# A change to a kernel

A Trainium2 kernel in raw Bass. Each change is traced through the code before it is run; then its result is given, and at the end why.

## The inputs

From the reference program:

~~~python
kernel_name = 'mk_conv_attn_hybrid_d4_conv_nchw1024_r4_a5df83'
~~~

The reference program's inputs, by name, type and shape:

~~~text
x: float32 [4, 256, 16, 16]
L0_conv_w1: float32 [64, 256, 1, 1]
L0_conv_gn1_scale: float32 [64]
L0_conv_gn1_bias: float32 [64]
L0_conv_w_off: float32 [27, 64, 3, 3]
L0_conv_b_off: float32 [27]
L0_conv_w2: float32 [64, 64, 3, 3]
L0_conv_gn2_scale: float32 [64]
L0_conv_gn2_bias: float32 [64]
L0_conv_w3: float32 [256, 64, 1, 1]
L0_conv_gn3_scale: float32 [256]
L0_conv_gn3_bias: float32 [256]
L1_conv_in_proj_w: float32 [768, 256]
L1_conv_in_proj_b: float32 [768]
L1_conv_dw_w: float32 [256, 1, 3]
L1_conv_dw_b: float32 [256]
L1_conv_dbc_w: float32 [34, 256]
L1_conv_dbc_b: float32 [34]
L1_conv_A_log: float32 [2, 8]
L1_conv_Dparam: float32 [2]
L1_conv_mobius: float32 [2, 4]
L1_conv_out_proj_w: float32 [256, 256]
L1_conv_out_proj_b: float32 [256]
L2_attn_w_qkv: float32 [256, 768]
L2_attn_w_proj: float32 [256, 256]
L2_attn_b_proj: float32 [256]
L2_ffn_gate_w: float32 [8, 256]
L2_ffn_w1: float32 [8, 512, 256]
L2_ffn_w2: float32 [8, 256, 512]
L2_ffn_w3: float32 [8, 512, 256]
L3_attn_Wq: float32 [256, 256]
L3_attn_Wk: float32 [256, 256]
L3_attn_Wv: float32 [256, 256]
L3_attn_Wo: float32 [256, 256]
L3_attn_bo: float32 [256]
L3_ffn_Wg: float32 [256, 8]
L3_ffn_W1: float32 [8, 256, 1024]
L3_ffn_W2: float32 [8, 256, 1024]
L3_ffn_W3: float32 [8, 1024, 256]
~~~

## The kernel

This version passes the check below. Parts that the changes do not touch are left out, as marked.

~~~python
from contextlib import ExitStack
import numpy as np
import concourse.bass as bass
from concourse import mybir
F32 = mybir.dt.float32
BF16 = mybir.dt.bfloat16
I32 = mybir.dt.int32
U32 = mybir.dt.uint32
ACT = mybir.ActivationFunctionType
ALU = mybir.AluOpType
AX_X = mybir.AxisListType.X
P = 128
B, C, HW = 4, 256, 16
# ... lines 14 to 24 left out
HALF = P // 2
MAXBLK = ((2 * TOK + E * (HALF - 1)) // HALF + 1) // 2
BANK = 512
class GroupNorm:
    def __init__(self, name, sb, sem, parts, cols, eps):
# ... lines 30 to 32 left out
        self.square = sb(f"{name}_square", [parts, cols])
# ... lines 34 to 46 left out
    def partition_moments(self, dve):
# ... lines 48 to 52 left out
        dve.tensor_tensor(self.square[:], self.moments[:, :, 0], self.moments[:, :, 0],
                          ALU.mult).then_inc(self.s_moments, 1)
        dve.wait_ge(self.s_moments, 2)
        dve.tensor_tensor(self.moments[:, :, 1], self.moments[:, :, 1], self.square[:],
# ... lines 57 to 61 left out
    def variance(self, dve, psum):
# ... lines 63 to 65 left out
        dve.tensor_tensor(self.square[:], self.group[:, :, 0], self.group[:, :, 0],
                          ALU.mult).then_inc(self.s_var, 1)
        dve.wait_ge(self.s_var, 2)
        dve.scalar_tensor_tensor(self.var[:], self.group[:, :, 1], self.eps, self.square[:],
# ... lines 70 to 107 left out
        self.before = take(NT, N)
# ... lines 109 to 184 left out
def deformable_conv(nc, sem, sbuf, psum, k):
    with ExitStack() as ctx:
# ... lines 187 to 250 left out
        def _(sp):
# ... lines 252 to 254 left out
            for dst, src in ((pair, k.dram["pair"]), (gn64, k.dram["gn64"]), (w_off, k.dram["w_off"]), (b_off, k.dram["b_off"]),
                             (grid, k.dram["grid"]), (iota, k.dram["iota"]), (w2, k.dram["w2"]), (k.ident_sb, k.dram["ident"]),
# ... lines 257 to 272 left out
        def _(dve):
# ... lines 274 to 349 left out
            xs = x[:].rearrange("p t b n -> p (t b) n")
            for i in range(CT * B):
                dve.scalar_tensor_tensor(pre[:, i, :], psum[:, i // 2, (i % 2) * N:(i % 2) * N + N],
                                         g3.scale[:, i:i + 1], xs[:, i, :], ALU.mult, ALU.add).then_inc(s_pre, 1)
# ... lines 354 to 418 left out
        def _(pe):
# ... lines 420 to 460 left out
            for b in range(B):
                for j in range(BANKS):
# ... lines 463 to 470 left out
                    for a in range(GROUP):
                        s, tap = (GROUP * j + a) // TAPS, (GROUP * j + a) % TAPS
                        for t in range(NT):
                            last = pe.transpose(psum[:, J % 4, a * N + P * t:a * N + P * t + P],
                                                weights[:, b % 2, t, tap, P * s:P * s + P], k.ident_sb[:])
# ... lines 476 to 489 left out
def selective_scan(nc, sem, sbuf, psum, k):
# ... lines 491 to 493 left out
    with ExitStack() as ctx:
# ... lines 495 to 506 left out
        xs = sb("xs", [P, CT, B, N + 2])
# ... lines 508 to 572 left out
        PAIRS = HEADS * B // 2
# ... lines 574 to 587 left out
        def _(pool):
            pool.memset(xs[:, :, :, 0:1], 0.0).then_inc(s_zero, 1)
            pool.memset(xs[:, :, :, N + 1:N + 2], 0.0).then_inc(s_zero, 1)
# ... lines 591 to 606 left out
        def _(dve):
# ... lines 608 to 611 left out
            for t in range(CT):
                dve.wait_ge(s_silu, t + 1)
                dve.wait_ge(s_zero, 2)
                dve.tensor_scalar(conv[:, t], xs[:, t, :, 0:N], dw[:, t, 0:1], dw[:, t, 3:4], ALU.mult, ALU.add).then_inc(s_cv, 1)
                dve.wait_ge(s_cv, 3 * t + 1)
                dve.scalar_tensor_tensor(conv[:, t], xs[:, t, :, 1:N + 1], dw[:, t, 1:2], conv[:, t],
                                         ALU.mult, ALU.add).then_inc(s_cv, 1)
                dve.wait_ge(s_cv, 3 * t + 2)
                dve.scalar_tensor_tensor(conv[:, t], xs[:, t, :, 2:N + 2], dw[:, t, 2:3], conv[:, t],
# ... lines 621 to 721 left out
        def _(act):
            act.wait_ge(s_w_in, 16 * 3)
            act.activation(warm[:], b_in[:], ACT.Silu)
            def silu_in(i):
                act.wait_ge(s_in, i + 1)
                source = psum[:, BANKS_IN[i]:BANKS_IN[i] + 2, :].rearrange("p a n -> p (a n)")
                if i < CT:
                    target = xs[:, i, :, 1:N + 1]
# ... lines 730 to 783 left out
        def _(pe):
            for h in range(HEADS):
                for r in range(NT):
                    for t in range(NT):
                        last = pe.transpose(psum[:, 4 + h, N * r + P * t:N * r + P * t + P],
                                            order[:, h, t, P * r:P * r + P], k.ident_sb[:])
# ... lines 790 to 811 left out
            for i in range(TT // 2):
                for a in range(2):
                    for t in range(CT):
                        last = pe.transpose(psum[:, i, C * a + P * t:C * a + P * t + P],
                                            xf[:, t, P * (2 * i + a):P * (2 * i + a) + P], k.ident_sb[:])
# ... lines 817 to 842 left out
            def sum_states(i):
# ... lines 844 to 847 left out
                pe.matmul(psum[:, 6 + pair % 2, :], k.ident_sb[:], prod[:, i % DEEP, :],
                          start=(s == 0), stop=(s == S - 1)).then_inc(s_acc, 1)
            def spread(i, row, bank, done):
                h, half = i // S // 2, i // S % 2
                pe.matmul(psum[:, bank + i % 2, :], select[:, row * S + i % S, :],
# ... lines 853 to 872 left out
            for i in range(TT // 2):
                for a in range(2):
                    for t in range(CT):
                        last = pe.transpose(psum[:, i, C * a + P * t:C * a + P * t + P],
                                            k.x1[:, t].rearrange("p b n -> p (b n)")[:, P * (2 * i + a):P * (2 * i + a) + P],
                                            k.ident_sb[:])
                last.then_inc(s_x1t, 1)
            pe.wait_ge(s_ys, PAIRS)
            for i in range(TT // 2):
                pe.wait_ge(s_x1o, i + 1)
                for a in range(2):
                    for h in range(HEADS):
                        last = pe.transpose(psum[:, i, C * a + P * h:C * a + P * h + P],
                                            y_scan[:, h, P * (2 * i + a):P * (2 * i + a) + P], k.ident_sb[:])
# ... lines 887 to 944 left out
def square_identity(pe, k, bank, times):
    for _ in range(times):
        pe.matmul(bank[:, 0:P], k.ident_sb[:], k.ident_sb[:], start=True, stop=True)
# ... lines 948 to 971 left out
def attention(nc, sem, sbuf, psum, k, w, causal, tag, prefetch):
    with ExitStack() as ctx:
# ... lines 974 to 1222 left out
        def _(pe):
            def turn_image(i):
                pe.wait_ge(ln.s_out, 2 * i + 2)
                for t in range(CT):
                    for a in range(2):
                        last = pe.transpose(psum[:, 4 + i, N * t + P * a:N * t + P * a + P],
                                            normed[:, 2 * i + a, P * t:P * t + P], k.ident_sb[:])
# ... lines 1230 to 1283 left out
            def turn_maxima(g, taken):
# ... lines 1285 to 1287 left out
                for t in range(NT):
                    last = pe.transpose(psum[0:GROUP, 0, P * t:P * t + P], maxima[:, g, t, :], k.ident_sb[:])
# ... lines 1290 to 1325 left out
            def turn_contexts(g):
                pe.wait_ge(s_raw, g + 1)
                for a in range(NT):
                    for j in range(NT):
                        last = pe.transpose(psum[:, 6 + g % 2, N * a + P * j:N * a + P * j + P],
                                            raw[:, g % 2, N * j + P * a:N * j + P * a + P], k.ident_sb[:])
                last.then_inc(s_ct, 1)
            def turn_back(g):
                pe.wait_ge(s_div, g + 1)
                for a in range(NT):
                    last = pe.transpose(psum[:, 6 + g % 2, P * a:P * a + P], ctx_t[:, g % 2, a, :], k.ident_sb[:])
# ... lines 1337 to 1377 left out
CHUNK = 512
CHUNK_COLS = 2 * CT * CHUNK + CHUNK // P * C
RING_CHUNKS = 6
PAIRED = (MAXBLK + 1) // 2 * 2
HALVES = TOK // HALF
# ... lines 1383 to 1388 left out
def experts_ffn(nc, sem, sbuf, psum, k, w, chunks, s_loaded, tag, finish=None):
    RING_EXPERTS = RING_CHUNKS // chunks
    with ExitStack() as ctx:
# ... lines 1392 to 1399 left out
        earlier = sb("earlier", [P, 2, P], BF16)
# ... lines 1401 to 1439 left out
        xs = sb("xs", [P, 2, C])
        x_t = sb("x_t", [P, 2, CT, P])
        silu = sb("silu", [P, 2, CHUNK])
        gated = sb("gated", [P, 2, CHUNK])
# ... lines 1444 to 1470 left out
        s_g = sm("gated")
# ... lines 1472 to 1481 left out
        X_BANK, Y_BANK, G_BANK = 7, 6, 4
        block = ctx.enter_context(nc.Block())
        PAIRS = MAXBLK // 2 - 1
# ... lines 1485 to 1512 left out
        def _(pool):
# ... lines 1514 to 1521 left out
            def load_x(j, odd, turned=None):
# ... lines 1523 to 1526 left out
                pool.nop(nofuse=True)
                pool.indirect_dma_start(out=xs[:, odd, :], out_offset=None, in_=k.rows_in,
                                        in_offset=bass.IndirectOffsetOnAxis(ap=from_now[:, odd:odd + 1], axis=0)
                                        ).then_inc(s_x[odd], 16)
            def store_y(j, odd):
# ... lines 1532 to 1534 left out
                pool.nop(nofuse=True)
# ... lines 1536 to 1553 left out
        def _(dve):
# ... lines 1555 to 1593 left out
            step(dve.tensor_scalar(base[:], base[:], float(HALF), None, ALU.mult))
# ... lines 1595 to 1634 left out
            def gate(q, b):
                dve.wait_ge(s_up, 2 * q + 2)
                dve.wait_ge(s_si, q + 1)
                dve.tensor_tensor(gated[:, b, :], silu[:, b, :], psum[:, 2 * b + 1, :], ALU.mult).then_inc(s_g, 1)
            def take_x(j, b):
                dve.wait_ge(s_xt, j + 1)
                dve.tensor_copy(x_t[:, b].rearrange("p t n -> p (t n)"), psum[:, X_BANK, 0:C]).then_inc(s_xto, 1)
            def copy_down(j, c, b):
                at = dve.value_load(table[0:1, 0, bass.ds(j, 1), 1:2], min_val=0, max_val=(RING_EXPERTS - 1) * chunks * CHUNK_COLS)
# ... lines 1644 to 1649 left out
                dve.tensor_copy(w_down[:, b, :], k.ring[:, bass.ds(at + start, CHUNK // P * C)]).then_inc(s_wd, 1)
# ... lines 1651 to 1696 left out
        def _(act):
# ... lines 1698 to 1704 left out
            act.activation(silu[:, 0, 0:1], k.ident_sb[:, 0:1], ACT.Silu)
# ... lines 1706 to 1708 left out
            def take_gated(q, b):
                act.wait_ge(s_gt, q + 1)
                act.activation(gated_t[:, b, :], psum[:, G_BANK + b, :], ACT.Copy).then_inc(s_gto, 1)
            def second_expert(j):
                act.wait_ge(s_table, 1)
                loads = act.value_load(table[0:1, 1, bass.ds(j, 1), 1:2], min_val=16, max_val=16 * E)
                at = act.value_load(table[0:1, 0, bass.ds(j, 1), 1:2], min_val=0,
                                    max_val=(RING_EXPERTS - 1) * chunks * CHUNK_COLS)
                return loads, at
            def copy_up(second, c, side, b):
                loads, at = second
# ... lines 1720 to 1723 left out
                act.activation(w_up[:, b, CT * CHUNK * side:CT * CHUNK * (side + 1)],
                               k.ring[:, bass.ds(at + start, CT * CHUNK)], ACT.Copy).then_inc(s_wu, 1)
            second = second_expert(0)
            for side in range(2):
                copy_up(second, 0, side, 0)
            if chunks == 1:
                second = second_expert(1)
            copy_up(second, chunks - 1, 0, 1)
            silu_of(0, 0)
            copy_up(second, chunks - 1, 1, 1)
            if chunks == 2:
                take_gated(0, 0)
                second = second_expert(1)
                copy_up(second, 0, 0, 0)
                silu_of(1, 1)
                copy_up(second, 0, 1, 0)
            def block_step(i, odd, more=True):
                j = 2 * i + (1 if odd else 2)
                if chunks == 2:
                    second = second_expert(j)
                    take_gated(2 * j - 1, 1)
                    copy_up(second, 1, 0, 1)
                    silu_of(2 * j, 0)
                    copy_up(second, 1, 1, 1)
                    take_gated(2 * j, 0)
                    if more:
                        second = second_expert(j + 1)
                        copy_up(second, 0, 0, 0)
                    silu_of(2 * j + 1, 1)
                    if more:
                        copy_up(second, 0, 1, 0)
                else:
                    take_gated(j - 1, 1 - odd)
                    if more:
                        second = second_expert(j + 1)
                        copy_up(second, 0, 0, 1 - odd)
                    silu_of(j, odd)
                    if more:
                        copy_up(second, 0, 1, 1 - odd)
            block_step(0, 1)
            block_step(0, 0)
            with act.Fori(1, PAIRS) as i:
                block_step(i, 1)
                block_step(i, 0)
            block_step(PAIRS, 1, more=False)
            take_gated(chunks * MAXBLK - 1, 1)
            if finish is not None:
                for i in range(TT // 2):
                    act.wait_ge(s_ft, i + 1)
                    act.activation(k.x1[:, :, i, :], psum[:, i, :].rearrange("p (t n) -> p t n", t=CT), ACT.Copy).then_inc(s_fo, 1)
        @block.tensor
        def _(pe):
            square_identity(pe, k, psum[:, 7, :], 9)
            for i in range(TT // 2):
                if i:
                    square_identity(pe, k, psum[:, 7, :], 3)
                pe.wait_ge(ln.s_out, 2 * i + 2)
                for t in range(CT):
                    for a in range(2):
                        last = pe.transpose(psum[:, i, N * t + P * a:N * t + P * a + P],
                                            normed[:, 2 * i + a, P * t:P * t + P], k.ident_sb[:])
                last.then_inc(s_ht, 1)
            pe.wait_ge(s_w, 16 * 9)
            pe.wait_ge(s_hto, TT // 2)
            for T in range(TT):
                for t in range(CT):
                    last = pe.matmul(psum[:, 4, E * T:E * T + E], h_t[:, t, P * T:P * T + P], gate_w[:, t, :],
                                     start=(t == 0), stop=(t == CT - 1))
            last.then_inc(s_lg, 1)
            pe.wait_ge(s_r, 8)
            ranks = psum[:, 5, 0:TT * E]
            pe.matmul(ranks, earlier[:, 0, :], either[:].rearrange("p t e -> p (t e)"), start=True, stop=False)
            for T in range(TT - 1):
                pe.matmul(ranks[:, E * (T + 1):].rearrange("p (t e) -> p t e", e=E), earlier[:, 1, :],
                          either[:, T:T + 1, :].broadcast_to([P, TT - 1 - T, E]), start=False, stop=(T == TT - 2))
            for T in range(TT):
                last = pe.matmul(psum[:, 6, 0:E], earlier[:, 1, :], either[:, T, :], start=(T == 0), stop=(T == TT - 1))
            last.then_inc(s_rank, 1)
            for c in range(2):
                pe.wait_ge(s_hot, c + 1)
                pe.wait_ge(s_lab, 2 * (c + 1))
                for T in range(TT):
                    last = pe.matmul(psum[:, 7, 0:2 * PAIRED], row_hot[:, c, T, :], label_hot[:, c, T].rearrange("p l b -> p (l b)"),
# ... lines 1807 to 1818 stand in the diff
                    pe.wait_ge(s_wu, 2 * q + side + 1)
                    for t in range(CT):
                        start = CHUNK * (CT * side + t)
                        pe.matmul(psum[0:HALF, 2 * b + side, :], x_t[:, xb, t, 0:HALF],
                                  k.ring[:, bass.ds(at + (CHUNK_COLS * c + start), CHUNK)], start=(t == 0), stop=(t == CT - 1))
                        last = pe.matmul(psum[HALF:P, 2 * b + side, :], x_t[:, xb, t, HALF:P],
                                         w_up[:, b, start:start + CHUNK], start=(t == 0), stop=(t == CT - 1))
                    last.then_inc(s_up, 1)
# ... lines 1827 to 1833 stand in the diff
                pe.wait_ge(s_wd, q + 1)
                for a in range(CHUNK // P):
                    start, stop = c == 0 and a == 0, c == chunks - 1 and a == CHUNK // P - 1
                    column = CHUNK_COLS * c + 2 * CT * CHUNK + C * a
                    pe.matmul(psum[0:HALF, Y_BANK, 0:C], gated_t[:, b, P * a:P * a + HALF],
                              k.ring[:, bass.ds(at + column, C)], start=start, stop=stop)
                    last = pe.matmul(psum[HALF:P, Y_BANK, 0:C], gated_t[:, b, P * a + HALF:P * a + P],
                                     w_down[:, b, C * a:C * a + C], start=start, stop=stop)
                last.then_inc(s_dn[c], 2)
            def ring_column(j):
                return pe.value_load(table[0:1, 0, bass.ds(j, 1), 0:1], min_val=0,
                                     max_val=(RING_EXPERTS - 1) * chunks * CHUNK_COLS)
            pe.wait_ge(s_slot, 1)
            square_identity(pe, k, psum[:, 6, :], 12)
            at = ring_column(0)
            turn_x(0, 0, 16)
            pe.wait_ge(s_xto, 1)
            up(0, 0, 0, at, 0)
            if chunks == 2:
                turn_gated(0, 0)
            turn_x(1, 1, 16)
            if chunks == 2:
                up(1, 0, 1, at, 1)
                down(0, 0, at, 0)
            def block_step(i, odd, at_before, more=True):
                j = 2 * i + (1 if odd else 2)
                at = ring_column(j)
                for c in range(chunks):
                    b = c if chunks == 2 else odd
                    q = chunks * j + c
                    turn_gated(q - 1, 1 - b)
                    if c == chunks - 1 and more:
                        turn_x(j + 1, 1 - odd, 16 * (i + 2))
                    if c == 0:
                        pe.wait_ge(s_xto, j + 1)
                    up(q, odd, b, at, c)
                    if c == chunks - 1:
                        before = j if chunks == 2 else j - 1
                        if above_zero(before):
                            pe.wait_ge(s_y, before)
                    if c == 0:
                        down(q - 1, 1 - b, at_before, chunks - 1)
                    else:
                        down(q - 1, 1 - b, at, c - 1)
                return at
            def turn(i):
                block_step(i, 0, block_step(i, 1, ring_column(2 * i)))
            turn(0)
            with pe.Fori(1, PAIRS) as i:
                turn(i)
            at = block_step(PAIRS, 1, ring_column(2 * PAIRS), more=False)
            turn_gated(chunks * MAXBLK - 1, 1)
            pe.wait_ge(s_y, MAXBLK - 1)
            down(chunks * MAXBLK - 1, 1, at, chunks - 1)
            if finish is not None:
                for i in range(TT // 2):
                    pe.wait_ge(s_t, 4 * (i + 1))
                    for t in range(CT):
                        for a in range(2):
                            last = pe.transpose(psum[:, i, N * t + P * a:N * t + P * a + P],
                                                k.t[:, 2 * i + a, P * t:P * t + P], k.ident_sb[:])
                    last.then_inc(s_ft, 1)
class Shared:
    pass
def _host_arrays(inputs):
    bf16 = mybir.dt.np(BF16)
    f = {n: np.asarray(a) for n, a in inputs.items()}
    a = {}
    def tiles(m, rows=P):
        return np.ascontiguousarray(m.reshape((m.shape[0] // rows, rows) + m.shape[1:]).swapaxes(0, 1))
    def per_image(v):
        return np.repeat(v[..., None], B, axis=-1)
    a["x"] = np.ascontiguousarray(f["x"].reshape(B, CT, P, N).transpose(2, 1, 0, 3))
    a["w1"] = np.tile(tiles(f["L0_conv_w1"].reshape(CB, C).T), (1, 1, 2))
    w_off = f["L0_conv_w_off"].reshape(27, CB, 3, 3).transpose(2, 1, 3, 0)
    a["w_off"] = np.stack([np.concatenate([w_off[0], w_off[1]]), np.concatenate([w_off[2], np.zeros_like(w_off[2])])], 1)
    a["b_off"] = np.tile(f["L0_conv_b_off"].reshape(1, 27), (P, 1))
    w2 = f["L0_conv_w2"].reshape(CB, CB, TAPS).transpose(1, 2, 0).reshape(CB, TAPS * CB)
    a["w2"] = np.concatenate([w2, np.zeros_like(w2)])
    w3 = f["L0_conv_w3"].reshape(C, CB).T
# ... lines 1914 to 1973 left out
    a["steps"] = np.tile(np.arange(0, TOK, HALF, dtype=np.float32), (P, 1))
# ... lines 1975 to 1979 left out
def build(nc, k, out):
    with ExitStack() as ctx:
# ... lines 1982 to 1985 left out
        psum = ctx.enter_context(nc.psum_tensor("psum", [P, 8, BANK], F32))
        k.ident_sb = sb("ident_sb", [P, P])
# ... lines 1988 to 2042 left out
~~~

## The check

Each version is built for the chip and then run in the instruction-level simulator with its race detector on. The run must end, and the outputs must be finite and agree with the reference within bounds. A version can fail by a data race, a semaphore race, a deadlock, NaN or inf, wrong values, a read of memory that it has not written, or a refusal by the build. The simulator fills memory that was never written with NaN and refuses most reads of bytes that still belong to an earlier tile.

## Change 1, to the kernel above

~~~diff
--- before.py
+++ after.py
@@ -1807,12 +1807,19 @@
                                      start=(c == 0 and T == 0), stop=(c == 1 and T == TT - 1))
             last.then_inc(s_turn, 1)
             pe.wait_ge(s_table, 1)
+            def turn_square(out, square):
+                pe.nop(nofuse=True)
+                for at in (0, HALF):
+                    for row in (0, HALF):
+                        last = pe.matmul(out[at:at + HALF, row:row + HALF], square[row:row + HALF, at:at + HALF],
+                                         k.ident_sb[row:row + HALF, row:row + HALF], start=True, stop=True)
+                return last
             def turn_x(j, b, loads):
                 pe.wait_ge(s_x[b], loads)
                 if above_zero(j):
                     pe.wait_ge(s_xto, j)
                 for t in range(CT):
-                    last = pe.transpose(psum[:, X_BANK, P * t:P * t + P], xs[:, b, P * t:P * t + P], k.ident_sb[:])
+                    last = turn_square(psum[:, X_BANK, P * t:P * t + P], xs[:, b, P * t:P * t + P])
                 last.then_inc(s_xt, 1)
             def up(q, xb, b, at, c):
                 for side in range(2):
@@ -1827,7 +1834,7 @@
             def turn_gated(q, b):
                 pe.wait_ge(s_g, q + 1)
                 for a in range(CHUNK // P):
-                    last = pe.transpose(psum[:, G_BANK + b, P * a:P * a + P], gated[:, b, P * a:P * a + P], k.ident_sb[:])
+                    last = turn_square(psum[:, G_BANK + b, P * a:P * a + P], gated[:, b, P * a:P * a + P])
                 last.then_inc(s_gt, 1)
             def down(q, b, at, c):
                 pe.wait_ge(s_gto, q + 1)
~~~

### Trace

1. Hunk 1 adds a helper `turn_square(out, square)`: one `pe.nop(nofuse=True)`, then four 64×64 fp32 matmuls against blocks of `k.ident_sb`. `turn_x` now calls it for `psum[:, X_BANK, ...]` (bank 7), reading `xs[:, b, ...]`. Hunk 2 makes `turn_gated` call it for `psum[:, G_BANK + b, ...]` (banks 4 and 5), reading `gated[:, b, ...]`. No semaphore, buffer or tag is added, and `last` still carries `s_xt` and `s_gt`.

2. Do the four blocks compute the transpose? With at=0, row=64, the stationary operand is `square[64:128, 0:64]` and the moving one is `ident[64:128, 64:128]`. The result is out[m, 64+n] = square[64+n, m]. The pairs (0,0), (0,64), (64,0), (64,64) cover all 128×128 elements once. The values are right.

3. Operands: K=64, M=64, N=64. `lhsT` and `rhs` share start partition `row`, and the output starts at partition `at`. Both are 0 or 64, which the Trainium skill on TensorE gives as tile positions set by operand starts. `out` and `square` are [128, 128] slices, so slicing them again stays in bounds. Nothing illegal shows.

4. `start=True, stop=True` on all four. Matmul (0,64) clears the bits of bank 7 on partitions 0–63 after (0,0) wrote columns 0–63. Only bits are cleared, not data, and no block accumulates later. For `turn_gated`, a=0..3 writes columns 0–511 of one bank under the same reasoning. No partial sum is lost here.

5. Input order. `turn_x(0, 0, 16)` still begins with `pe.wait_ge(s_x[b], loads)`; at j=1 the guard waits for `s_xto` to reach 1, so DVE's copy from bank 7 is finished. `turn_gated(0, 0)` waits for `s_g` at 1. These waits precede the nop on the same queue, so inputs and reuse of the banks remain guarded. The loop's first trip, i=1 odd, has j=3 and calls `turn_x(4, 0, 48)`, whose wait is likewise unchanged. The final `turn_gated(chunks * MAXBLK - 1, 1)` also keeps its wait.

6. Completion. One increment sits on (64,64) of the last t or a. The Trainium skill on TensorE states that MATMULs complete in program order, including tiled ones, so one increment on the last covers the group. Counts of `s_xt` and `s_gt` per call stay at one, so no wait starves.

7. Are two writes to one bank kept apart inside the group? Earlier, each transpose used all 128 rows, so no row tiles existed. Now (at=0,row=0) sits in row tile 0 and writes bank 7, partitions 0–63, columns 0–63. Directly after, (at=0,row=64) sits in row tile 64 and writes bank 7, partitions 0–63, columns 64–127. These are the same bank and the same quadrants 0 and 1, from different row tiles. The pair at=64 does likewise in quadrants 2 and 3.

8. Does anything separate them? The only extra instruction is the nop, and it stands before the four matmuls, not between (0,0) and (0,64). Nor is it a completion fence: the Trainium skill on PSUM says a nop waits only for dispatch. The same page says different row tiles may not access one PSUM bank at once, that software must synchronise them, and that such writes into one bank and quadrant raise the collision error. Disjoint columns do not help, since the conflict goes by bank and quadrant.

9. Can they overlap? Distinct row groups run concurrently, about 4 ns apart, by the TensorE page. Program-order completion does not prevent simultaneous writes, so the suspicion of step 7 stands. By contrast, `up` and `down` pair `psum[0:HALF]` with `psum[HALF:P]` using all 128 contraction rows: column tiles in different quadrants, which may share a bank.

10. Forecast. Values, extents, semaphore counts and bits hold. The one fault is the pair of row tiles writing one bank and quadrant, met first in `turn_x(0, 0, 16)` and repeated in every `turn_gated`. Whether the detector treats TensorE's own consecutive writes as ordered is the remaining doubt. A PSUM bank conflict is the likelier end.

Verdict before the run: it fails with a data race (chance of passing: 36 in 100).

### Result

The version failed with a data race.

~~~text
PsumBankConflict: PSUM bank conflict (core 0): PE WRITE(psum) and the earlier PE WRITE(psum) both use PSUM bank 7, partitions 0-31, and nothing orders them: the earlier instruction is PE instruction #1208 and engine PE is only synchronized with PE instructions through #1195. PSUM collision: two Tensor Engine matmuls from different row tiles (stationary operands at SBUF partitions 0 and 64, tiling mode 64x64) write the same PSUM bank quadrant (partitions 0-63 and 0-63) without ordering. The PE array runs different row tiles of one tiling mode concurrently; on trn2 this is NRT error 1004 (PSUM_COLLISION) at 4 or more fp32 columns per matmul and silently wrong sums at 1-2 columns.
Prior Instruction I-4436 :  PE Matmult out=[dt.float32@psum_set+3584:[[4096, 64], [1, 64]]] in=[dt.float32@ident_sb_set:[[128, 64], [1, 64]], dt.float32@f2_xs_set:[[512, 64], [1, 64]]] start_tensor_calc=True stop_tensor_calc=True tile_size=(64, 64) tile_position=(0, 0) 
Current Instruction I-4437 :  PE Matmult out=[dt.float32@psum_set+3648:[[4096, 64], [1, 64]]] in=[dt.float32@ident_sb_set+8256:[[128, 64], [1, 64]], dt.float32@f2_xs_set+32768:[[512, 64], [1, 64]]] start_tensor_calc=True stop_tensor_calc=True tile_size=(64, 64) tile_position=(64, 0) 
~~~

## Trying a fix

Steps 7 to 9 found this. I-4436 and I-4437 are the blocks (at=0, row=0) and (at=0, row=64) of `turn_square`, at SBUF partitions 0 and 64, both writing bank 7, partitions 0-63. Contracting all 128 rows per half removes the row tiles for both callers.

~~~diff
--- before.py
+++ after.py
@@ -1811,7 +1811,5 @@
                 pe.nop(nofuse=True)
                 for at in (0, HALF):
-                    for row in (0, HALF):
-                        last = pe.matmul(out[at:at + HALF, row:row + HALF], square[row:row + HALF, at:at + HALF],
-                                         k.ident_sb[row:row + HALF, row:row + HALF], start=True, stop=True)
+                    last = pe.matmul(out[at:at + HALF, :], square[:, at:at + HALF], k.ident_sb[:], start=True, stop=True)
                 return last
             def turn_x(j, b, loads):
~~~

Each matmul now uses all 128 rows, so only column tiles remain, and their outputs at partitions 0 and 64 lie in different quadrants, as in `up` and `down`. Product with the whole identity still gives the transpose, and semaphore counts stay. The new risk is that a non-finite element in one half of `xs` or `gated` would spread through zero products to the other half; the rows are likely all loaded and finite. Chance of passing: 90 in 100.

The patched version passed the check.

The pass shows that the check accepts column tiles in different quadrants of one bank, in both callers; the patched version was not run on a chip. The patch cures the fault and adds no wait. It gives up the split by `row`, so two 128-row matmuls replace four 64×64 blocks. The forecast's "likely all loaded and finite" rested on left-out lines; the run met no non-finite output.

## Why change 1 failed

The rule comes from the message and the Trainium skill on PSUM: different row tiles of one tiling mode must not write one bank × quadrant unordered, even at disjoint columns. The old `pe.transpose` calls used all 128 rows, so no row tiles arose. A run on the chip would be harmed: the skill gives error 1004 at four or more columns, and these matmuls write 64 (not run).

The trace in hindsight. Steps 7 and 8 decided it, and step 9 rightly added that ordered completion does not prevent simultaneous writes.

The result settles the doubt of step 10: the checker does not treat consecutive TensorE writes from different row tiles of one tiling mode into one bank and quadrant as ordered. Bank 7 and `xs` at b=0 fit its forecast of the first call, though the message does not name the call. The patched version keeps the nop, which ordered nothing between the matmuls and played no part in the cure.

To carry over. When a full-height matmul or transpose is split into blocks along the contraction rows, check whether blocks starting at different SBUF partitions write the same PSUM bank and quadrant with nothing ordering them, even at disjoint columns.
